# A change to a kernel

A Trainium2 kernel in raw Bass. Each change is traced through the code before it is run; then its result is given, and at the end why.

## The inputs

From the reference program:

~~~python
kernel_name = 'mk_adj_preln_d4_adj_r2_9f3f6d'
~~~

The reference program's inputs, by name, type and shape:

~~~text
x: float32 [8, 1024, 64]
adj: float32 [1024, 1024]
L0_gnn_H: float32 [1024, 64]
L0_gnn_W: float32 [64, 64]
L0_gnn_W_ind: float32 [64, 64]
L0_gnn_a_node: float32 [64]
L0_gnn_a_gn: float32 [64]
L0_gnn_a_ge: float32 [64]
L0_gnn_fcW: float32 [64, 128]
L0_gnn_fcb: float32 [128]
L0_gnn_av: float32 [128]
L1_gnn_W: float32 [64, 64]
L1_gnn_a: float32 [128]
L2_gnn_net_params: float32 [8192]
L3_gnn_Wh: float32 [8, 64, 128]
L3_gnn_bh: float32 [8, 128]
L3_gnn_W_out: float32 [1024, 64]
L3_gnn_b_out: float32 [64]
~~~

## The kernel

This version passes the check below. Parts that the changes do not touch are left out, as marked.

~~~python
from contextlib import ExitStack, contextmanager
import concourse.bass as bass
from concourse import mybir
ALU = mybir.AluOpType
ACT = mybir.ActivationFunctionType
F32 = mybir.dt.float32
F32R = mybir.dt.float32r
BF16 = mybir.dt.bfloat16
AX = mybir.AxisListType.X
P = 128
B, N, F = 8, 1024, 64
NT = N // P
HALF = N // 2
QUARTER = N // 4
HEADS, HID = 8, 128
# ... lines 16 to 20 left out
    def __init__(self, eng, sem, base=0):
        self.eng, self.sem, self.base, self.n = eng, sem, base, 0
# ... lines 23 to 28 left out
    before = nc.snapshot_sems()
# ... lines 30 to 34 left out
def layer_norm(nc, m, name, g):
    with ExitStack() as ctx:
# ... lines 37 to 50 left out
        loaded = nc.alloc_semaphore(name + "_loaded")
# ... lines 52 to 57 left out
        def _(sp):
            sp.wait_ge(cleared, len(g.clear))
            for place, src in g.loads:
                sp.dma_start(place, src).then_inc(loaded, 16)
            sp.wait_ge(loaded, 16 * len(g.loads))
        @block.vector
        def _(dve):
            link = Chain(dve, step)
            for q in range(parts):
                r = slice(q * rp, (q + 1) * rp)
                link(dve.tensor_reduce(mean[:, r], x[:, r, :], AX, ALU.add))
                link(dve.tensor_scalar(mean[:, r], mean[:, r], 1.0 / F, None, ALU.mult))
                dve.tensor_tensor(h[:, r, :], x[:, r, :],
                                  mean[:, r].unsqueeze(2).to_broadcast([P, rp, F]),
                                  ALU.subtract).then_inc(centred, 1)
            for q in range(parts):
                r = slice(q * rp, (q + 1) * rp)
                dve.wait_ge(squared, q + 1)
                ins = dve.tensor_reduce(var[:, r], sq[:, r, :], AX, ALU.add)
                link(ins)
            dve.tensor_scalar(var[:], var[:], 1.0 / F, EPS, ALU.mult, ALU.add).then_inc(var_ready, 1)
# ... lines 79 to 81 left out
            dve.scalar_tensor_tensor(out=h, in0=h, scalar=0.0,
                                     in1=var[:].unsqueeze(2).to_broadcast([P, rows, F]),
                                     op0=ALU.max, op1=ALU.mult)
        @block.scalar
        def _(act):
            for q in range(parts):
                r = slice(q * rp, (q + 1) * rp)
# ... lines 89 to 92 left out
def attention_pipeline(nc, m, ctx, name, vector_tiles):
    a = Mem()
    a.vector_tiles = vector_tiles
    def sb(n, shape, dt=F32):
        return ctx.enter_context(nc.sbuf_tensor(f"{name}_{n}", shape, dt))
    def sem(n):
        return nc.alloc_semaphore(f"{name}_{n}")
# ... lines 100 to 104 left out
    a.row_inv = sb("row_inv", [P, 2, NT])
    a.inv_cols = sb("inv_cols", [P, HALF])
    a.z = sb("z", [P, 2, HALF])
# ... lines 108 to 113 left out
    a.inv_ready = sem("inv_ready")
    a.inv_turned = sem("inv_turned")
    a.inv_copied = sem("inv_copied")
    a.z_ready = sem("z_ready")
    a.z_normed = sem("z_normed")
    return a
def pe_turn(pe, m, a, g, t, first):
    pe.wait_ge(a.exp_ready, g * NT + t + 1)
    for half in range(2):
        if not (first and t == 0):
            pe.wait_ge(a.copied[half], g * NT + t)
        for k in range(4):
            j = half * 4 + k
            ins = pe.transpose(m.ps_turn[:, half, k * P:(k + 1) * P],
                               a.weights[:, t % 3, j * P:(j + 1) * P], m.ident[:])
        ins.then_inc(a.turned[half], 1)
def pe_inverse_rows(pe, m, a, g, par):
    pe.wait_ge(a.inv_ready, g + 1)
    for t in range(NT):
        side, col = t // 2 % 2, t // 4 * QUARTER + t % 2 * P
        ins = pe.matmul(m.ps_misc[side * F:(side + 1) * F, 1, col:col + P],
                        a.row_inv[:, par, t:t + 1].to_broadcast([P, F]), m.ident[:],
                        start=True, stop=True)
    ins.then_inc(a.inv_turned, 1)
def pe_values(pe, m, a, g, half, js, values):
# ... lines 139 to 141 left out
    for j in js:
        for side in range(2):
            i = half * HALF + side * QUARTER
# ... lines 145 to 147 left out
    if half == 1 and js[-1] == NT - 1:
        ins.then_inc(a.z_ready, 1)
# ... lines 150 to 153 left out
def dve_mask(dve, m, a, g, par, t, scores, mask, first, alone=False):
# ... lines 155 to 159 left out
    dve.tensor_tensor_reduce(a.masked[:, t % 2, :], scores, mask, -1.0, HUGE, ALU.add, ALU.min,
# ... lines 161 to 167 left out
def dve_inverse(dve, m, a, g, par):
    dve.wait_ge(a.exp_ready, g * NT + NT)
    dve.reciprocal(a.row_inv[:, par, :], a.row_sum[:, par, :]).then_inc(a.inv_ready, 1)
def dve_normalise(dve, m, a, g, par):
    dve.wait_ge(a.z_ready, g + 1)
    dve.wait_ge(a.inv_copied, g + 1)
    dve.tensor_tensor(a.z[:, par, :], m.ps_misc[:, 0, :], a.inv_cols[:], ALU.mult)\
       .then_inc(a.z_normed, 1)
def act_exp(act, m, a, g, par, t, first):
# ... lines 177 to 179 left out
    act.activation(a.weights[:, t % 3, :], a.masked[:, t % 2, :], ACT.Exp, scale=-1.0,
# ... lines 181 to 193 left out
def split(nc, ctx, name, shape):
    return (ctx.enter_context(nc.sbuf_tensor(name + "_hi", shape, F32R)),
            ctx.enter_context(nc.sbuf_tensor(name + "_lo", shape, F32R)))
def empty_rows(nc, m):
    with ExitStack() as ctx:
# ... lines 199 to 212 left out
        def _(dve):
# ... lines 214 to 220 left out
            dve.tensor_scalar(sign[:], top[:], 0.0, -1.0, ALU.is_gt, ALU.mult).then_inc(found, 1)
            dve.wait_ge(found, 2)
            dve.wait_ge(counted, 1)
            dve.scalar_tensor_tensor(out=m.row_scale[:], in0=m.ps_score[:, 0, 0:NT * B]
                                     .rearrange("p (t b) -> p t b", b=B), scalar=0.0,
                                     in1=sign[:], op0=ALU.is_gt, op1=ALU.mult)
            dve.wait_ge(turned, 1)
            dve.tensor_scalar(m.marks[:], m.ps_score[:, 1, :], ZERO_COL, None, ALU.mult)
        @block.tensor
        def _(pe):
# ... lines 231 to 237 left out
            for t in range(NT):
                ins = pe.matmul(m.ps_score[:, 1, t * P:(t + 1) * P], zero[:, t, :], m.ident[:],
                                start=True, stop=True)
            ins.then_inc(turned, 1)
def last_attention(nc, m, w, d, x_saved):
    name = "hid"
    HEAD_UNITS = B * HEADS
    UNITS = HEAD_UNITS + B
    TILES = UNITS * NT
    Q = 32
    NB = N // Q
    RING = 4
    with ExitStack() as ctx:
        def sb(n, shape, dt=F32):
            return ctx.enter_context(nc.sbuf_tensor(f"{name}_{n}", shape, dt))
        def sem(n):
            return nc.alloc_semaphore(f"{name}_{n}")
# ... lines 255 to 263 left out
        row_inv = sb("row_inv", [P, 2, NT])
        inv_cols = sb("inv_cols", [P, P, NT])
        z = sb("z", [P, N])
        hidden = sb("hidden", [P, N])
        share = sb("share", [P, HALF])
        inv_rows = nc.dram_tensor("hid_inv_rows", (2, P, NT), F32).ap()
        row_space = nc.dram_tensor("hid_row_space", (2 * B, N, F), F32).ap()
        mark_rows = nc.dram_tensor("hid_mark_rows", (B, N), F32).ap()
        masks = sb("masks", [P, 2, N], BF16)
        x_in = wz[:].rearrange("p h d -> p (h d)").rearrange("p (k t f) -> p k t f", k=2, f=F)
        col_mask = sb("col_mask", [P, 2, N], BF16)
        col_flag = sb("col_flag", [P, B, NT], BF16)
# ... lines 276 to 283 stand in the diff
        gram_split = sem("gram_split")
        x_copied = sem("x_copied")
        rows_loaded = sem("rows_loaded")
        out_rows_loaded = sem("out_rows_loaded")
        weights_loaded = sem("weights_loaded")
        rows_saved = sem("rows_saved")
# ... lines 290 to 305 left out
        z_ready = sem("z_ready")
        z_normed = sem("z_normed")
        inv_ready = sem("inv_ready")
# ... lines 309 to 311 left out
        hidden_read = sem("hidden_read")
        hidden_done = sem("hidden_done")
        out_ready = sem("out_ready")
        out_taken = sem("out_taken")
        out_added = sem("out_added")
        rows_turned = sem("rows_turned")
        rows_back = sem("rows_back")
        flag_step = sem("flag_step")
        flags_ready = sem("flags_ready")
# ... lines 321 to 329 stand in the diff
        stored = sem("stored")
        def wide(lo):
            return m.ps_low[:, lo:lo + 2, :].rearrange("p a n -> p (a n)")
        def y_banks(g):
            return 0 if g == 0 else 2
        def prep_bank(n, k):
            return k if n == 0 else 1
        def batch_of(g):
            return g // HEADS if g < HEAD_UNITS else g - HEAD_UNITS
        def turn_back(p):
            if p % HEADS == 2 and HEADS < p < HEAD_UNITS + HEADS:
                return p // HEADS - 1
            return None
# ... lines 343 to 360 stand in the diff
                             allow_slow_non_contiguous=True).then_inc(col_stored, 16)
            def spread_flags(b):
# ... lines 363 to 368 stand in the diff
            def load_x(b):
                if b >= 2:
# ... lines 371 to 376 stand in the diff
            def store(b):
                sp.wait_ge(final_ready, b + 1)
                sp.dma_start(d["out"][:, :, b, :], x_in[:, b % 2, :, :]).then_inc(stored, 16)
            def load_marks(b):
                sp.dma_start(m.marks[:], mark_rows[b].rearrange("(a n) -> a n", a=1).to_broadcast([P, N]))\
                  .then_inc(marks_loaded, 16)
            sp.dma_start(mark_rows, m.marks[0:B, :]).then_inc(marks_stored, 16)
            for place, src in w.loads:
                sp.dma_start(place, src).then_inc(weights_loaded, 16)
# ... lines 386 to 395 stand in the diff
                    if g:
                        sp.wait_ge(z_normed, g)
                    sp.dma_start(inv_cols[:].rearrange("p i t -> p (i t)"),
                                 inv_rows[g % 2].rearrange("(a p) t -> a (p t)", a=1).to_broadcast([P, N]))\
                        .then_inc(inv_spread, 16)
                if g % HEADS == HEADS - 3 and g // HEADS + 1 < B:
                    sp.wait_ge(y_split, g + 3)
                    load_marks(g // HEADS + 1)
# ... lines 404 to 420 stand in the diff
                if HEAD_UNITS <= g < UNITS:
                    load_x(g - HEAD_UNITS)
                if HEAD_UNITS - 3 <= g < UNITS - 3:
                    spread_flags(g - HEAD_UNITS + 3)
            sp.wait_ge(stored, 16 * B)
        @block.tensor
        def _(pe):
            def turn_rows(n, part, bank):
                for k in range(4):
                    t = 4 * part + k
                    for c in range(2):
                        ins = pe.matmul(m.ps_low[c * F:(c + 1) * F, bank, k * P:(k + 1) * P],
                                        m.h[:, t, n, :], m.ident[:], start=True, stop=True)
                return ins
            def rows_of_out(b):
                pe.wait_ge(out_added, (HEADS - 1) * (b + 1))
                for t in range(NT):
                    c, k = t // 2, t % 2
                    ins = pe.matmul(m.ps_low[k * F:(k + 1) * F, 1, c * P:(c + 1) * P], m.h[:, t, b, :],
                                    m.ident[:], start=True, stop=True)
                ins.then_inc(rows_turned, 1)
            def project(g):
                if g >= HEAD_UNITS:
                    pe.wait_ge(rows_back, g - HEAD_UNITS + 1)
# ... lines 445 to 448 left out
                for half in range(2):
                    for k in range(2):
                        ins = pe.matmul(m.ps_low[:, y_banks(g) + half, :], gram[k][:, g % HEADS, :],
                                        xs[:, g // HEADS % 2, half * HALF:(half + 1) * HALF],
                                        start=(k == 0), stop=(k == 1))
                ins.then_inc(y_ready, 1)
            def score(i):
# ... lines 456 to 462 left out
                for half in range(2):
                    for k in range(2):
                        ins = pe.matmul(m.ps_score[:, i % 2, half * HALF:(half + 1) * HALF],
                                        xs[:, batch_of(g) % 2, t * P:(t + 1) * P],
                                        y[g % 2][k][:, half * HALF:(half + 1) * HALF],
                                        start=(k == 0), stop=(k == 1))
                ins.then_inc(scores_ready, 1)
            def values(g, part):
                if part == 0:
                    if g >= HEAD_UNITS:
                        pe.wait_ge(out_rows_loaded, 16 * P // Q * (g - HEAD_UNITS + 1))
                    elif g % HEADS == 0:
                        pe.wait_ge(rows_loaded, 16 * P // Q * (g // HEADS + 1))
                    pe.wait_ge(tile_turned, (g + 1) * NT)
                    if g:
                        pe.wait_ge(hidden_read, g)
                    if g + 2 < UNITS:
                        pe.wait_ge(y_copied, g + 3)
                for b in range(part * NB // 4, (part + 1) * NB // 4):
                    c = b % 2
                    for a in range(P // Q):
                        ins = pe.matmul(m.ps_low[c * F:(c + 1) * F, a, 0:NT * Q],
                                        x_rep[a * Q:(a + 1) * Q, batch_of(g) % 2, b, :],
                                        weights_t[a * Q:(a + 1) * Q, g % 2, b, :, :],
# ... lines 487 to 489 left out
            def head_out(g):
                pe.wait_ge(z_normed, g + 1)
                if g:
                    pe.wait_ge(out_taken, g)
                for half in range(2):
                    ins = pe.matmul(m.ps_low[:, half, :], wz[:, g % HEADS, :],
# ... lines 496 to 509 stand in the diff
                pe.wait_ge(z_ready, g + 2)
                for half in range(2):
                    ins = pe.matmul(m.ps_low[half * F:(half + 1) * F, 0, :], wo[:, g % HEADS, :],
                                    hidden[:, half * HALF:(half + 1) * HALF],
                                    start=True, stop=True)
                ins.then_inc(out_ready, 1)
# ... lines 516 to 519 left out
            for h in range(HEADS):
# ... lines 521 to 523 left out
                pe.matmul(m.ps_low[:, h % 2, 0:P], w2, w2, start=True, stop=True).then_inc(gram_ready, 1)
# ... lines 525 to 529 left out
            for g in range(UNITS + 2):
                n, u = g // HEADS + 1, g % HEADS
                for t in range(NT):
                    if g * NT + t + 2 < TILES:
                        score(g * NT + t + 2)
                    if t == 0:
                        if n < B and u in (4, 5):
                            pe.wait_ge(x_split, 2 * n + u - 3)
                        if g and turn_back(g - 1) is not None:
                            pe.wait_ge(rows_back, turn_back(g - 1) + 1)
# ... lines 540 to 543 left out
                    if 2 <= t < 6 and 1 <= g <= UNITS:
                        values(g - 1, t - 2)
                    if t == 6 and n < B and u in (3, 4):
                        pe.wait_ge(z_ready, g)
                        turn_rows(n, u - 3, prep_bank(n, u - 3)).then_inc(x_turned, 1)
                    if t == 6 and turn_back(g) is not None:
                        pe.wait_ge(z_ready, g)
                        rows_of_out(turn_back(g))
                    if t == 6 and 2 <= g < HEAD_UNITS + 2:
                        project_out(g - 2)
                    if t == 7 and g + 2 < UNITS:
                        if g:
                            pe.wait_ge(z_ready, g)
# ... lines 557 to 560 left out
        def _(dve):
            def split_rows(n, part):
                dve.wait_ge(x_hi_ready, 2 * n + part + 1)
                cols = slice(part * HALF, (part + 1) * HALF)
                dve.tensor_tensor(xs[F:P, n % 2, cols], m.ps_low[F:P, prep_bank(n, part), :],
                                  xs[F:P, n % 2, cols], ALU.subtract).then_inc(x_split, 1)
            def find_largest(b):
                dve.wait_ge(rows_back, b + 1)
                dve.tensor_reduce(largest[:, b, :], m.h[:, :, b, :], AX, ALU.max, apply_absolute_value=True)\
                   .then_inc(flag_step, 1)
            def build_mask(i):
                b, t = i // NT - HEAD_UNITS, i % NT
                if t == 0:
                    dve.wait_ge(col_spread, 16 * (b + 1))
# ... lines 575 to 578 left out
            def mask_tile(i):
# ... lines 580 to 583 left out
                if g < HEAD_UNITS:
                    mask, scale = m.mask[:, t, :], m.row_scale[:, t, g // HEADS:g // HEADS + 1]
                else:
                    b = g - HEAD_UNITS
                    dve.wait_ge(mask_built, b * NT + t + 1)
                    mask, scale = masks[:, t % 2, :], row_flag[:, b, t:t + 1]
                dve.tensor_tensor_reduce(ring[:, i % RING, :], m.ps_score[:, i % 2, :], mask, scale, HUGE,
                                         ALU.add, ALU.min,
                                         neg_max[:, g % 2, t:t + 1]).then_inc(masked_ready, 1)
            def turn_tile(i):
                g, t = i // NT, i % NT
                dve.wait_ge(exp_ready, i + 1)
                if t == 0 and g >= 2:
                    dve.wait_ge(values_ready, g - 1)
                dve.transpose(weights_t[:, g % 2, :, t, :],
                              ring[:, i % RING, :].rearrange("p (b j) -> p b j", j=Q)).then_inc(tile_turned, 1)
            def leaky(g):
                dve.wait_ge(hidden_read, g + 1)
# ... lines 602 to 610 stand in the diff
                dve.wait_ge(gram_hi, h + 1)
                dve.tensor_tensor(gram[1][:, h, :], m.ps_low[:, h % 2, 0:P], gram[0][:, h, :],
                                  ALU.subtract).then_inc(gram_split, 1)
            dve.wait_ge(x_copied, 16)
            mask_tile(0)
            mask_tile(1)
            for g in range(UNITS + 2):
                n, u = g // HEADS + 1, g % HEADS
                for t in range(NT):
# ... lines 620 to 626 left out
                    if t == 1 and 1 <= g <= UNITS:
# ... lines 628 to 630 left out
                    if t == 1 and g and turn_back(g - 1) is not None:
                        find_largest(turn_back(g - 1))
# ... lines 633 to 635 left out
        def _(act):
            def round_rows(n, part):
                act.wait_ge(x_turned, 2 * n + part + 1)
                act.copy(xs[:, n % 2, part * HALF:(part + 1) * HALF],
                         m.ps_low[:, prep_bank(n, part), :]).then_inc(x_hi_ready, 1)
            def round_y(g):
# ... lines 642 to 645 left out
                if g >= HEAD_UNITS:
                    act.copy(xs[0:F, g % 2, :], m.ps_low[0:F, 2:4, :].rearrange("p a n -> p (a n)"))
# ... lines 648 to 654 left out
            def exp_tile(i):
                g, t = i // NT, i % NT
                act.wait_ge(masked_ready, i + 1)
                act.activation(ring[:, i % RING, :], ring[:, i % RING, :], ACT.Exp, scale=-1.0,
                               bias=neg_max[:, g % 2, t:t + 1],
                               accum_out=row_sum[:, g % 2, t:t + 1]).then_inc(exp_ready, 1)
            def copy_z(g):
# ... lines 662 to 664 left out
                act.copy(z[:].rearrange("p (t a j) -> p a t j", t=NT, a=P // Q),
                         m.ps_low[:, :, 0:NT * Q].rearrange("p a (t j) -> p a t j", j=Q)).then_inc(z_ready, 1)
            def activate(g):
# ... lines 668 to 670 left out
                act.activation(hidden[:], wide(0), ACT.Identity, bias=bias[:, g % HEADS:g % HEADS + 1])\
                   .then_inc(hidden_read, 1)
            def final_activate(g):
                b = g - HEAD_UNITS
                act.wait_ge(hidden_ready, g + 1)
                act.wait_ge(out_ready, HEAD_UNITS)
# ... lines 677 to 684 stand in the diff
                if adds > 0:
                    act.wait_ge(out_added, adds)
                if g % HEADS == 0:
                    act.copy(m.h[:, :, g // HEADS, :], m.ps_low[:, 0, :].rearrange("p (t f) -> p t f", f=F))\
                        .then_inc(out_taken, 1)
                else:
                    act.copy(share[:], m.ps_low[:, 0, :]).then_inc(out_taken, 1)
            def take_rows(b):
                act.wait_ge(rows_turned, b + 1)
                act.copy(m.h[:, :, b, :].rearrange("p (h c) f -> p h c f", h=2),
                         m.ps_low[:, 1, :].rearrange("p (c h f) -> p h c f", h=2, f=F)).then_inc(rows_back, 1)
            round_rows(0, 0)
            round_rows(0, 1)
            for h in range(HEADS):
                act.wait_ge(gram_ready, h + 1)
                act.copy(gram[0][:, h, :], m.ps_low[:, h % 2, 0:P]).then_inc(gram_hi, 1)
# ... lines 701 to 703 left out
            for g in range(UNITS + 2):
                n, u = g // HEADS + 1, g % HEADS
                for t in range(NT):
                    if g < UNITS:
                        exp_tile(g * NT + t)
                    if t == 0 and g + 1 < UNITS:
# ... lines 710 to 714 left out
                    if t == 3 and HEAD_UNITS <= g + 1 < UNITS:
                        copy_lo(g + 1)
                    if t == 6 and 1 <= g <= UNITS:
# ... lines 718 to 720 left out
                    if t == 6 and turn_back(g) is not None:
                        take_rows(turn_back(g))
                    if t == 6 and n < B and u in (3, 4):
                        round_rows(n, u - 3)
                    if t == 7 and g + 2 < UNITS:
                        round_y(g + 2)
        @block.gpsimd
        def _(pool):
            def split_y(g):
                pool.wait_ge(y_copied, g + 1)
                pool.wait_ge(y_hi, g + 1)
                if g >= HEAD_UNITS:
                    pool.tensor_tensor(y[g % 2][1][:], y_wide[:], y[g % 2][0][:], ALU.subtract)\
# ... lines 734 to 737 left out
                pool.tensor_tensor(y_wide[:], y_wide[:], y[g % 2][0][:], ALU.subtract).then_inc(y_lo, 1)
                pool.wait_ge(y_lo, g + 1)
                pool.tensor_tensor(y[g % 2][1][:], y_wide[:], m.marks[:], ALU.add).then_inc(y_split, 1)
            def normalise(g):
                pool.wait_ge(z_ready, g + 1)
                pool.wait_ge(inv_spread, 16 * (g + 1))
                rows = z[:].rearrange("p (t i) -> p t i", t=NT)
                pool.tensor_tensor(rows, rows, inv_cols[:].rearrange("p i t -> p t i"), ALU.mult)\
                    .then_inc(z_normed, 1)
            def add_out(g):
                if g % HEADS == 0:
                    return
                adds = g - g // HEADS - 1
                pool.wait_ge(out_taken, g + 1)
                if adds > 0:
                    pool.wait_ge(out_added, adds)
# ... lines 754 to 768 stand in the diff
                    .then_inc(flags_ready, 1)
                pool.tensor_scalar(row_flag[:, b, :], largest[:, b, :], 0.0, -1.0, ALU.is_gt, ALU.mult)\
                    .then_inc(flags_ready, 1)
            def add_x(g):
                b = g - HEAD_UNITS
                link = Chain(pool, final_step, b)
                pool.wait_ge(hidden_read, g + 1)
                pool.wait_ge(x_in_loaded, 16 * (b + 1))
# ... lines 777 to 794 stand in the diff
def project(nc, m, ctx, name, weight, width, dests):
    turned = ctx.enter_context(nc.sbuf_tensor(name + "_turned", [P, B // 2, N], F32))
    ready = nc.alloc_semaphore(name + "_ready")
    copied = nc.alloc_semaphore(name + "_copied")
    done = nc.alloc_semaphore(name + "_done")
    taken = [nc.alloc_semaphore(f"{name}_taken{i}") for i in range(2)]
    with ExitStack() as inner:
# ... lines 802 to 804 left out
        def _(pe):
            for q in range(B // 2):
                if q >= 2:
                    pe.wait_ge(copied, q - 1)
                for t in range(NT):
                    ins = pe.transpose(m.ps_score[:, q % 2, t * P:(t + 1) * P],
                                       m.h[:, t, 2 * q:2 * q + 2, :].rearrange("p a f -> p (a f)"),
                                       m.ident[:])
# ... lines 813 to 842 left out
def mix(nc, m, ctx, name, values, finish, act_finish=None):
# ... lines 844 to 848 left out
    with ExitStack() as inner:
# ... lines 850 to 869 left out
        def _(dve):
            for t in range(NT):
                dve.wait_ge(rounded, t + 1)
                dve.tensor_tensor(lo[:, t, :], values(t), hi[:, t, :], ALU.subtract).then_inc(parted, 1)
# ... lines 874 to 876 left out
class Weights:
    def __init__(self, nc, ctx, name):
        self.nc, self.ctx, self.name, self.clear, self.loads = nc, ctx, name, [], []
    def buffer(self, n, shape):
        return self.ctx.enter_context(self.nc.sbuf_tensor(f"{self.name}_{n}", shape, F32))
# ... lines 882 to 935 left out
def graph_layer(nc, m, g):
    with ExitStack() as ctx:
        for r in range(2):
            with ExitStack() as part:
# ... lines 940 to 942 left out
                def finish(dve, t, ps):
# ... lines 944 to 947 left out
                    return dve.scalar_tensor_tensor(out=x, in0=ps, scalar=0.0, in1=x,
                                                    op0=ALU.max, op1=ALU.add)
                mix(nc, m, part, f"gl{r}_m", lambda t: zw[:, t, :, :].rearrange("p b f -> p (b f)"), finish)
def graph_attention_layer(nc, m, g):
    name = "gat"
    with ExitStack() as ctx:
        def sb(n, shape, dt=F32):
            return ctx.enter_context(nc.sbuf_tensor(f"{name}_{n}", shape, dt))
        def sem(n):
            return nc.alloc_semaphore(f"{name}_{n}")
# ... lines 958 to 961 left out
        with ExitStack() as prep:
# ... lines 963 to 966 left out
            def _(pe):
                rows = w_rows[:].rearrange("o a f -> o (a f)")
                pe.matmul(m.ps_misc[:, 0, 0:P], rows, a_cols[:, 1:2].to_broadcast([F, P]),
# ... lines 970 to 973 left out
            def _(dve):
# ... lines 975 to 977 left out
                for k in range(2):
                    half = slice(k * F, (k + 1) * F)
# ... lines 980 to 987 left out
        z_exp = sb("z_exp", [P, HALF])
# ... lines 989 to 998 left out
        def _(pe):
# ... lines 1000 to 1014 left out
            for u in range(B):
# ... lines 1016 to 1028 left out
                if u:
                    pe.wait_ge(a.z_normed, u)
# ... lines 1031 to 1036 left out
        def _(act):
# ... lines 1038 to 1047 left out
            def exp_z(u):
                act.wait_ge(a.z_normed, u + 1)
# ... lines 1050 to 1072 left out
        def _(dve):
# ... lines 1074 to 1084 left out
            def add(u):
# ... lines 1086 to 1110 left out
def hypergraph_layer(nc, m, g):
    name = "hyp"
    EN = F
    with ExitStack() as ctx:
        def sb(n, shape, dt=F32):
            return ctx.enter_context(nc.sbuf_tensor(f"{name}_{n}", shape, dt))
# ... lines 1117 to 1120 left out
        ones = sb("ones", [P, P])
# ... lines 1122 to 1138 left out
        with ExitStack() as part:
            def psb(n, shape, dt=F32):
                return part.enter_context(nc.sbuf_tensor(f"{name}_{n}", shape, dt))
            def sem(n):
                return nc.alloc_semaphore(f"{name}_{n}")
# ... lines 1144 to 1156 left out
            def _(pe):
# ... lines 1158 to 1163 left out
                for half in range(2):
                    cols = slice(half * HALF, (half + 1) * HALF)
# ... lines 1166 to 1170 left out
                for half in range(2):
                    cols = slice(half * HALF, (half + 1) * HALF)
# ... lines 1173 to 1203 left out
        with ExitStack() as part:
# ... lines 1205 to 1208 left out
            def psb(n, shape, dt=F32):
                return part.enter_context(nc.sbuf_tensor(f"{name}_{n}", shape, dt))
            def sem(n):
                return nc.alloc_semaphore(f"{name}_{n}")
# ... lines 1213 to 1224 left out
            def _(pe):
                def spread_scores(b):
                    if b >= 2:
                        pe.wait_ge(copied, b - 1)
                    for half in range(2):
                        cols = slice(half * HALF, (half + 1) * HALF)
# ... lines 1231 to 1289 left out
            def _(dve):
# ... lines 1291 to 1300 left out
                def scale(b):
                    dve.wait_ge(summed, b + 1)
                    dve.tensor_scalar(edge_rows[:, b, :], m.ps_misc[:, b % 2, 0:F],
                                      row_sum[:, b:b + 1], None, ALU.mult).then_inc(scaled, 1)
# ... lines 1305 to 1321 left out
        with ExitStack() as part:
            def psb(n, shape, dt=F32):
                return part.enter_context(nc.sbuf_tensor(f"{name}_{n}", shape, dt))
            def sem(n):
                return nc.alloc_semaphore(f"{name}_{n}")
# ... lines 1327 to 1330 left out
            hidden = psb("hidden", [P, B, P])
# ... lines 1332 to 1387 left out
            def _(dve):
# ... lines 1389 to 1393 left out
                dve.tensor_copy(rows_t[:].rearrange("p (a b) e -> p a (b e)", a=2),
                                m.ps_score[0:F, :, 0:HALF]).then_inc(copied, 1)
                dve.tensor_copy(elus_t[:].rearrange("p (a b) e -> p a (b e)", a=2),
                                m.ps_score[0:F, :, HALF:N]).then_inc(copied, 1)
# ... lines 1398 to 1414 left out
        with ExitStack() as part:
            def psb(n, shape, dt=F32):
                return part.enter_context(nc.sbuf_tensor(f"{name}_{n}", shape, dt))
            def sem(n):
                return nc.alloc_semaphore(f"{name}_{n}")
# ... lines 1420 to 1424 left out
            share = psb("share", [P, 4, B * F])
# ... lines 1426 to 1449 left out
            def _(pe):
                with pe.Fori(0, slot_count(pe)) as k:
# ... lines 1452 to 1456 left out
                    def row_pair(t):
                        pe.wait_ge(rows_taken, k * NT + max(t + 1, 3))
                        row, away = row_banks(t)
                        cols = slice(t * P, (t + 1) * P)
# ... lines 1461 to 1476 left out
            def _(act):
                with act.Fori(0, slot_count(act)) as k:
                    act.wait_ge(beta_asked, k + 1)
                    act.activation(beta[:], beta[:], ACT.Exp, scale=-1.0).then_inc(beta_exped, 1)
# ... lines 1481 to 1506 left out
            def _(dve):
# ... lines 1508 to 1515 left out
                with dve.Fori(0, slot_count(dve)) as k:
                    link = Chain(dve, step, 2 + k * steps)
                    dve.wait_ge(small_ready, k + 1)
                    dve.tensor_tensor(beta[:], small[:, :, B:2 * B], gate[:], ALU.add).then_inc(beta_asked, 1)
                    dve.wait_ge(coef_taken, k + 1)
                    link(dve.tensor_tensor(coef[:], small[:, :, 0:B], best[:], ALU.subtract))
                    dve.scalar_tensor_tensor(out=coef[:], in0=coef[:], scalar=0.0,
                                             in1=linked[:].unsqueeze(2).to_broadcast([P, NT, B]),
                                             op0=ALU.min, op1=ALU.mult).then_inc(coef_asked, 1)
# ... lines 1525 to 1527 left out
                    def scale_away(t):
# ... lines 1529 to 1531 left out
                        dve.tensor_tensor(by_batch(diff[:, t % 2, :]), by_batch(row_banks(t)[1]),
                                          along(beta, t), ALU.mult).then_inc(diff_ready, 1)
# ... lines 1534 to 1567 left out
def mix_pair(nc, m, name, neighbours, coef_sum, fc_w, fc_b, av):
    with ExitStack() as ctx:
        def sb(n, shape, dt=F32):
            return ctx.enter_context(nc.sbuf_tensor(f"{name}_{n}", shape, dt))
        def sem(n):
            return nc.alloc_semaphore(f"{name}_{n}")
# ... lines 1574 to 1584 left out
        def _(pe):
# ... lines 1586 to 1606 left out
            for b in range(B):
                q = b // 2
                for s in range(2):
# ... lines 1610 to 1613 left out
                    for half in range(2):
                        cols = slice(half * HALF, (half + 1) * HALF)
# ... lines 1616 to 1625 left out
        def _(act):
# ... lines 1627 to 1634 left out
            act.activation(first[:], first[:], ACT.Exp, scale=-1.0).then_inc(exped, 1)
        @block.vector
        def _(dve):
# ... lines 1638 to 1652 left out
            for b in range(B):
# ... lines 1654 to 1659 left out
                dve.tensor_tensor(apart[:, b % 2, :], tanhs[:, b % 2, 0, :], tanhs[:, b % 2, 1, :],
                                  ALU.subtract).then_inc(parted, 1)
# ... lines 1662 to 1674 left out
def load(nc, m, d):
    with ExitStack() as ctx:
# ... lines 1677 to 1680 left out
        def _(sp):
            for t in range(0, NT, 4):
                sp.dma_start(m.x[:, t:t + 4], d["x"][:, t:t + 4]).then_inc(x_loaded, 16)
            sp.wait_ge(x_loaded, 16 * (NT // 4))
        @block.gpsimd
        def _(pool):
            pool.memset(m.ident[:], 0.0).then_inc(zeroed, 1)
# ... lines 1688 to 1690 left out
def prepare_graph(nc, m, adj):
    with ExitStack() as ctx:
# ... lines 1693 to 1712 left out
        def _(dve):
            for t in range(NT):
                dve.tensor_scalar(m.mask[:, t, :], adj[:, t, :], 0.0, NEG, ALU.is_le, ALU.mult)
            dve.tensor_reduce(m.deg_inv[:], adj[:], AX, ALU.add).then_inc(summed, 1)
# ... lines 1717 to 1720 left out
def four_layers(nc, d, stages=None):
    with ExitStack() as ctx:
        m = Mem()
        def sb(n, shape, dt=F32):
            return ctx.enter_context(nc.sbuf_tensor(n, shape, dt))
# ... lines 1726 to 1729 left out
        m.ident = sb("ident", [P, P])
# ... lines 1731 to 1733 left out
        m.ps_low = ctx.enter_context(nc.psum_tensor("ps_low", [P, 4, HALF], F32))
# ... lines 1735 to 1798 left out
~~~

## The check

Each version is built for the chip and then run in the instruction-level simulator with its race detector on. The run must end, and the outputs must be finite and agree with the reference within bounds. A version can fail by a data race, a semaphore race, a deadlock, NaN or inf, wrong values, a read of memory that it has not written, or a refusal by the build. The simulator fills memory that was never written with NaN and refuses most reads of bytes that still belong to an earlier tile.

## Change 1, to the kernel above

~~~diff
--- before.py
+++ after.py
@@ -276,8 +276,10 @@
         row_flag = sb("row_flag", [P, B, NT])
         largest = sb("largest", [P, B, NT])
         fold = sb("fold", [P, F])
-        ones = sb("ones", [P, P], F32R)
-        out_bias = sb("out_bias", [P, F], F32R)
+        out_bias = sb("out_bias", [P, F])
+        shifted = sb("shifted", [P, NT, F])
+        inv_high = sb("inv_high", [P, 2, NT])
+        inv_low = sb("inv_low", [P, 2, NT])
         col_rows = nc.dram_tensor("hid_col_rows", (B, N), BF16).ap()
         gram_ready = sem("gram_ready")
         gram_hi = sem("gram_hi")
@@ -321,9 +323,11 @@
         col_stored = sem("col_stored")
         col_spread = sem("col_spread")
         mask_built = sem("mask_built")
-        bias_cleared = sem("bias_cleared")
         bias_loaded = sem("bias_loaded")
-        bias_ready = sem("bias_ready")
+        rows_shifted = sem("rows_shifted")
+        shifted_saved = sem("shifted_saved")
+        inv_step = sem("inv_step")
+        scales_ready = sem("scales_ready")
         x_in_loaded = sem("x_in_loaded")
         final_step = sem("final_step")
         final_ready = sem("final_ready")
@@ -343,18 +347,22 @@
         block = ctx.enter_context(nc.Block())
         @block.sync
         def _(sp):
-            def load_rows(k, loaded):
-                sp.dma_start(row_space[k].rearrange("(t p) f -> p t f", p=P), m.h[:, :, k % B, :])\
+            def load_rows(n):
+                sp.dma_start(row_space[n].rearrange("(t p) f -> p t f", p=P), m.h[:, :, n, :])\
                   .then_inc(rows_saved, 16)
-                sp.wait_ge(rows_saved, 16 * (k + 1))
+                sp.wait_ge(rows_saved, 16 * (n + 1))
+                replicate(n, rows_loaded)
+            def replicate(k, loaded):
                 for a in range(P // Q):
                     sp.dma_start(x_rep[a * Q:(a + 1) * Q, k % 2, :, :],
                                  row_space[k].rearrange("(b c) f -> c b f", c=Q)).then_inc(loaded, 16)
+            def save_shifted(b):
+                sp.wait_ge(rows_shifted, b + 1)
+                sp.dma_start(row_space[B + b].rearrange("(t p) f -> p t f", p=P), shifted[:])\
+                  .then_inc(shifted_saved, 16)
             def load_bias():
-                sp.wait_ge(bias_cleared, 1)
-                for k in range(2):
-                    sp.dma_start(share[k * Q:k * Q + 1, 0:F],
-                                 d["L3_gnn_b_out"].rearrange("(a f) -> a f", a=1)).then_inc(bias_loaded, 16)
+                sp.dma_start(out_bias[:], d["L3_gnn_b_out"].rearrange("(a f) -> a f", a=1).to_broadcast([P, F]))\
+                  .then_inc(bias_loaded, 16)
             def store_flags(b):
                 sp.wait_ge(flags_ready, 2 * b + 2)
                 sp.dma_start(col_rows[b].rearrange("(t p) -> p t", p=P), col_flag[:, b, :],
@@ -363,6 +371,8 @@
                 sp.wait_ge(col_stored, 16 * (b + 1))
                 if b >= 2:
                     sp.wait_ge(mask_built, (b - 1) * NT)
+                if b:
+                    sp.wait_ge(col_spread, 16 * b)
                 sp.dma_start(col_mask[:, b % 2, :],
                              col_rows[b].rearrange("(a n) -> a n", a=1).to_broadcast([P, N]))\
                     .then_inc(col_spread, 16)
@@ -371,6 +381,8 @@
                     sp.wait_ge(stored, 16 * (b - 1))
                 else:
                     sp.wait_ge(hidden_ready, HEAD_UNITS)
+                if b:
+                    sp.wait_ge(x_in_loaded, 16 * b)
                 sp.dma_start(x_in[:, b % 2, :, :],
                              x_saved.rearrange("p (t b f) -> p t b f", b=B, f=F)[:, :, b, :])\
                     .then_inc(x_in_loaded, 16)
@@ -386,10 +398,10 @@
             sp.dma_start(x_saved, m.x[:].rearrange("p t b f -> p (t b f)")).then_inc(x_copied, 16)
             sp.wait_ge(marks_stored, 16)
             load_marks(0)
-            load_rows(0, rows_loaded)
+            load_rows(0)
             load_bias()
             for g in range(UNITS + 2):
-                if g < UNITS:
+                if g < HEAD_UNITS:
                     sp.wait_ge(inv_ready, g + 1)
                     sp.dma_start(inv_rows[g % 2], row_inv[:, g % 2, :]).then_inc(inv_stored, 16)
                     sp.wait_ge(inv_stored, 16 * (g + 1))
@@ -404,17 +416,19 @@
                 if g % HEADS == 1 and g // HEADS + 1 < B:
                     if g >= HEADS:
                         sp.wait_ge(values_ready, g - 1)
-                    load_rows(g // HEADS + 1, rows_loaded)
+                    load_rows(g // HEADS + 1)
                 if g == HEAD_UNITS - 4:
-                    sp.wait_ge(rows_back, 1)
+                    sp.wait_ge(shifted_saved, 16)
                     sp.wait_ge(values_ready, HEAD_UNITS - HEADS)
-                    load_rows(B, out_rows_loaded)
+                    replicate(B, out_rows_loaded)
                 if HEAD_UNITS <= g < UNITS - 1:
                     b = g - HEAD_UNITS + 1
-                    sp.wait_ge(rows_back, b + 1)
+                    sp.wait_ge(shifted_saved, 16 * (b + 1))
                     sp.wait_ge(values_ready, g)
-                    load_rows(B + b, out_rows_loaded)
+                    sp.wait_ge(out_rows_loaded, 16 * P // Q * b)
+                    replicate(B + b, out_rows_loaded)
                 if g and turn_back(g - 1) is not None:
+                    save_shifted(turn_back(g - 1))
                     store_flags(turn_back(g - 1))
                 if g >= HEAD_UNITS + 2:
                     store(g - HEAD_UNITS - 2)
@@ -496,14 +510,11 @@
                                     z[:, half * HALF:(half + 1) * HALF], start=True, stop=True)
                 ins.then_inc(hidden_ready, 1)
             def final_rows(g):
-                pe.wait_ge(bias_ready, 2)
-                pe.wait_ge(z_normed, g + 1)
+                pe.wait_ge(z_ready, g + 1)
                 pe.wait_ge(out_taken, HEAD_UNITS)
-                pe.matmul(m.ps_low[:, 0, :], ones[:],
-                          out_bias[:].unsqueeze(1).to_broadcast([P, NT, F]), start=True, stop=False)
                 for t in range(NT):
                     ins = pe.matmul(m.ps_low[:, 0, t * F:(t + 1) * F], z[:, t * P:(t + 1) * P], fold[:],
-                                    start=False, stop=(t == NT - 1))
+                                    start=True, stop=True)
                 ins.then_inc(hidden_ready, 1)
             def project_out(g):
                 pe.wait_ge(hidden_done, g + 1)
@@ -602,9 +613,17 @@
                 dve.scalar_tensor_tensor(out=hidden[:], in0=hidden[:], scalar=0.01, in1=hidden[:],
                                          op0=ALU.mult, op1=ALU.max).then_inc(hidden_done, 1)
             def invert(g):
-                if g >= 2:
+                if g >= HEAD_UNITS + 2:
+                    dve.wait_ge(hidden_read, g - 1)
+                elif g >= 2:
                     dve.wait_ge(inv_stored, 16 * (g - 1))
                 dve.reciprocal(row_inv[:, g % 2, :], row_sum[:, g % 2, :]).then_inc(inv_ready, 1)
+                if g >= HEAD_UNITS:
+                    dve.wait_ge(inv_ready, g + 1)
+                    dve.tensor_scalar(inv_high[:, g % 2, :], row_inv[:, g % 2, :], 0.99, None, ALU.mult)\
+                       .then_inc(scales_ready, 1)
+                    dve.tensor_scalar(inv_low[:, g % 2, :], row_inv[:, g % 2, :], 0.01, None, ALU.mult)\
+                       .then_inc(scales_ready, 1)
             split_rows(0, 0)
             split_rows(0, 1)
             for h in range(HEADS):
@@ -677,8 +696,14 @@
                 act.wait_ge(out_added, (HEADS - 1) * B)
                 if b:
                     act.wait_ge(final_ready, b)
-                act.activation(hidden[:, 0:HALF], m.ps_low[:, 0, :], ACT.Relu, scale=0.99)
-                act.activation(share[:], m.ps_low[:, 0, :], ACT.Identity, scale=0.01).then_inc(hidden_read, 1)
+                act.wait_ge(scales_ready, 2 * b + 2)
+                for t in range(NT):
+                    cols = slice(t * F, (t + 1) * F)
+                    act.activation(hidden[:, cols], m.ps_low[:, 0, cols], ACT.Relu,
+                                   scale=inv_high[:, g % 2, t:t + 1])
+                    ins = act.activation(share[:, cols], m.ps_low[:, 0, cols], ACT.Identity,
+                                         scale=inv_low[:, g % 2, t:t + 1])
+                ins.then_inc(hidden_read, 1)
             def take_out(g):
                 act.wait_ge(out_ready, g + 1)
                 adds = g - (g + HEADS - 1) // HEADS
@@ -754,15 +779,14 @@
                 out = m.h[:, :, g // HEADS, :]
                 pool.tensor_tensor(out, out, share[:].rearrange("p (t f) -> p t f", f=F), ALU.add)\
                     .then_inc(out_added, 1)
-            def spread_bias():
-                pool.tensor_scalar(ones[:], m.ident[:], 0.0, 1.0, ALU.mult, ALU.add)
-                pool.tensor_tensor(fold[:], m.ident[:, 0:F], m.ident[:, F:P], ALU.add)
-                pool.wait_ge(bias_loaded, 32)
-                pool.tensor_copy(out_bias[:], share[:, 0:F]).then_inc(bias_ready, 1)
-                pool.wait_ge(bias_ready, 1)
-                pool.tensor_tensor(out_bias[Q:2 * Q, :], share[Q:2 * Q, 0:F], out_bias[Q:2 * Q, :], ALU.subtract)\
-                    .then_inc(bias_ready, 1)
-                pool.wait_ge(bias_ready, 2)
+            def shift_rows(b):
+                if b == 0:
+                    pool.wait_ge(bias_loaded, 16)
+                else:
+                    pool.wait_ge(shifted_saved, 16 * b)
+                pool.wait_ge(rows_back, b + 1)
+                pool.tensor_tensor(shifted[:], m.h[:, :, b, :], out_bias[:].unsqueeze(1).to_broadcast([P, NT, F]),
+                                   ALU.add).then_inc(rows_shifted, 1)
             def find_empty(b):
                 pool.wait_ge(flag_step, b + 1)
                 pool.tensor_scalar(col_flag[:, b, :], largest[:, b, :], 0.0, NEG, ALU.is_equal, ALU.mult)\
@@ -777,18 +801,17 @@
                 x = x_in[:, b % 2, :, :].rearrange("p t f -> p (t f)")
                 link(pool.tensor_tensor(x, x, share[:], ALU.add))
                 pool.tensor_tensor(x, x, hidden[:, 0:HALF], ALU.add).then_inc(final_ready, 1)
-            pool.memset(share[:, 0:F], 0.0).then_inc(bias_cleared, 1)
+            pool.tensor_tensor(fold[:], m.ident[:, 0:F], m.ident[:, F:P], ALU.add)
             split_y(0)
             for g in range(UNITS + 2):
                 if g + 1 < UNITS:
                     split_y(g + 1)
-                if g == 1:
-                    spread_bias()
                 if g >= HEAD_UNITS + 2:
                     add_x(g - 2)
                 if g and turn_back(g - 1) is not None:
+                    shift_rows(turn_back(g - 1))
                     find_empty(turn_back(g - 1))
-                if 1 <= g <= UNITS:
+                if 1 <= g <= HEAD_UNITS:
                     normalise(g - 1)
                 if 2 <= g < HEAD_UNITS + 2:
                     add_out(g - 2)
~~~

### Trace

1. The diff in order.
 - Buffers: `ones` goes; `out_bias` becomes F32 `[P, F]`; `shifted`, `inv_high` and `inv_low` are new.
 - Semaphores: `bias_cleared` and `bias_ready` go; `rows_shifted`, `shifted_saved`, `inv_step` and `scales_ready` are new.
 - SP: `load_rows` is split into save and `replicate`; `save_shifted` is new; `load_bias` becomes a broadcast; `spread_flags` and `load_x` wait on their own earlier DMA; the inverse round trip stops at HEAD_UNITS.
 - PE: `final_rows` drops the bias matmul and waits `z_ready`.
 - DVE: `invert` makes the two scales.
 - ACT: `final_activate` works per tile with pointer scales.
 - Pool: `shift_rows` replaces `spread_bias`; `normalise` stops at unit 63; `fold` is built first.

2. Arithmetic. Is adding the bias before the attention equal to adding it afterwards? ACT takes `row_sum` from the same exps that weigh the rows, so the normalised weights sum to 1 and sum(w·(x+b))/sum(w) = out + b. `final_rows` puts row i of tile t on partition i, columns `t*F:(t+1)*F`, and `row_inv[:, slot, t]` is the inverse of the sum for that partition and tile. Scale `0.99*inv` is positive, so Relu(scale·z) = 0.99·relu(z·inv), and the Identity gives 0.01·z·inv. The sum is the leaky value. `largest` still reads the unshifted `m.h`, as the flags need. The values agree.

3. PSUM of `final_rows`. Eight matmuls each with `start=True` go to bank 0. The Trainium skill's PSUM page says the first flag clears bits over the bank, not data, and the column ranges 0-63, 64-127, … 448-511 are disjoint with nothing accumulated across them. Bank 0 was last read by `copy_z(g)`, whose completion is `z_ready` g+1, exactly the new wait. `out_taken` 64 closes the earlier `take_out` reads.

4. `z_normed` now stops at 64. Who waits beyond that? SP's wait sits inside `if g < HEAD_UNITS`; `head_out` runs `wz[:, g % HEADS, :]` for head units; `final_rows` no longer uses it. The waits of `copy_z` (662 to 664) are left out. The old code needed that copy to follow PE's read of z, which `normalise` alone cannot show; nothing printed makes it depend on `z_normed`. SP spreads 64 times and `normalise` takes units 0 to 63 at pool g=1..64, so those counts match.

5. `invert` slots. g=64 waits `inv_stored` 16*63, meaning the stores of units 0..62 are done and slot 0 is free. g=65 waits 16*64, the last store that exists. g=66 waits `hidden_read` 65, so `final_activate(64)` has read slot 0 of the scales. g=71 waits 70, unit 69. The reads of `row_inv` by `tensor_scalar` come after `dve.wait_ge(inv_ready, g + 1)`, whose only incrementer is the reciprocal before it. The DVE read-after-write is therefore semaphored, as the Trainium skill's VectorE page requires.

6. Can `invert` deadlock? `values(g, 0)` waits `hidden_read` g, and runs at PE trip g+1, t=2. So unit g-2 was already activated before the values of unit g-1, one trip earlier than `invert(g)` is needed. `final_activate(64)` waits `scales_ready` 2, given by `invert(64)`, which itself needs only `inv_stored` and the exps of unit 64. At unit 71 it waits 16, the total of 8 × 2. The call site of `invert` is partly left out, but the old SP loop waited `inv_ready` for every unit, so all 72 are made. No loop closes.

7. `shift_rows` and `save_shifted`. `turn_back` gives b=0 at p=10 and b=7 at p=66, so both run at g=11, 19, … 67. Pool at g=11 waits `bias_loaded` 16 (one DMA now, count 16) and `rows_back` 1, from ACT at trip 10. At g=19 it waits `shifted_saved` 16 before overwriting `shifted`. At g=67 it waits 112. Could Pool and SP block each other? SP at trip 11 waits `z_normed` 11 at that trip, which Pool gives after `shift_rows(0)`; `shift_rows(0)` needs nothing from SP's trip 11. SP then reaches `save_shifted(0)` with `rows_shifted` 1 already coming. Saves are chained through Pool, so at most one is in flight on `shifted_saved`.

8. `replicate`. At g=60 it waits `shifted_saved` 16 and `values_ready` 56: batch 6, the last user of `x_rep` slot 0, is finished. At g=64, b=1: 32, `values_ready` 64, `out_rows_loaded` 64, slot 1. At g=70, b=7: 128, `values_ready` 70, `out_rows_loaded` 448. The save for b=7 is issued at g=67, before that. The DRAM read follows a full completion count, as the DMA page of the Trainium skill requires.

9. Does removing the inverse waits leave shared DMA semaphores ambiguous after g=64? `out_rows_loaded` is now awaited before the next four DMAs; `col_spread` and `x_in_loaded` likewise with `16 * b`. `stored`: `load_x(b)` at g=64+b waits 16*(b-1), right after `store(b-2)`, so only one store is pending; `store(6)` and `store(7)` meet only the final 128. `col_stored`: store 6 is at g=59, store 7 alone at g=67. `spread_flags(6)` at g=67 needs 112; the seven earlier stores precede the full `inv_stored` waits of g=60..63. Store completion is not FIFO per issuing engine by the DMA page. But the early `col_stored` waits of the version that passes run with the same DMAs and same order up to g=63; the change does not thin anything there. A small doubt stays at trip 67, where store 7 could supply increments for an unfinished store 6 that has had eight trips to land.

10. `fold` has no increment of its own. PE first reads it at unit 64. Pool then runs `split_y` with `y_split` and 64 `normalise` calls; PE waits `z_normed` 64 in `head_out(63)`. Each Q7 core takes Pool instructions in order, and completion of a later instruction needs all eight cores, so `fold` is complete. `m.ident` is filled in an earlier block.

11. `share` and `hidden`. The memset and bias DMA into `share` are gone; its first write is `take_out`, its first read `add_out` after `out_taken`. In `final_activate` the waits `out_ready` 64, `out_added` 56 and `final_ready` b are retained, so Pool's and PE's reads are closed. The single increment is on the last of 16 activations, and ScalarE's queue is strict FIFO.

12. Legality. ACTIVATE takes `[128,1]` pointer scales, and F32 `inv_high[:, s, t:t+1]` is one. Pool touches only SBUF. The bias DMA is F32 to F32, no cast, and covers all 128 partitions. `row_space` has 2*B slots and the saves use 8..15. Space grows by under 2 KiB per partition; the total cannot be formed. `inv_step` is unused.

13. Weighing. No certain fault appears. The riskiest new access is ACT's read of the two-slot scales while DVE refills them; `dve.wait_ge(hidden_read, g - 1)` closes the refill and `act.wait_ge(scales_ready, 2 * b + 2)` the read. What remains is a possible ambiguity on DMA counts and the left-out waits of `copy_z`. The forecast is a pass.

Verdict before the run: it passes the check (chance of passing: 85 in 100).

### Result

The version passed the check. It also gave the right result on a Trainium2 chip.

## Why change 1 passed

A near version failed with a semaphore race:

~~~text
SemaphoreRace: DVE (I-23066) waits for semaphore $140 hid_col_spread >= 48, which can be met by SP (I-6185) (incremented it to 48) and also by SP (I-6196) (incremented it to 64): on hardware the wait may pass after either.
~~~

From that version to this one:

~~~diff
--- before.py
+++ after.py
@@ -372,4 +372,6 @@
                 if b >= 2:
                     sp.wait_ge(mask_built, (b - 1) * NT)
+                if b:
+                    sp.wait_ge(col_spread, 16 * b)
                 sp.dma_start(col_mask[:, b % 2, :],
                              col_rows[b].rearrange("(a n) -> a n", a=1).to_broadcast([P, N]))\
@@ -380,4 +382,6 @@
                 else:
                     sp.wait_ge(hidden_ready, HEAD_UNITS)
+                if b:
+                    sp.wait_ge(x_in_loaded, 16 * b)
                 sp.dma_start(x_in[:, b % 2, :, :],
                              x_saved.rearrange("p (t b f) -> p t b f", b=B, f=F)[:, :, b, :])\
@@ -422,4 +426,5 @@
                     sp.wait_ge(shifted_saved, 16 * (b + 1))
                     sp.wait_ge(values_ready, g)
+                    sp.wait_ge(out_rows_loaded, 16 * P // Q * b)
                     replicate(B + b, out_rows_loaded)
                 if g and turn_back(g - 1) is not None:
~~~

The easiest place to break is `col_spread`, one semaphore for all eight spread DMAs. `spread_flags(b)` runs at g = 61 + b, so b=2 is issued at trip 63 and b=3 at trip 64. The wait `sp.wait_ge(mask_built, (b - 1) * NT)` at b=3 asks for 16, which shows only spreads 0 and 1 landed.

Spread 2 may still be in flight when spread 3 starts, and `dve.wait_ge(col_spread, 16 * (b + 1))` for b=2 waits for 48. The near version's message shows this pair: 48 "can be met by" one SP DMA that counts to 48 and by another that counts to 64.

The added `if b:` with `sp.wait_ge(col_spread, 16 * b)` holds spread 3 until 48 is reached, so no later DMA can fill the earlier count. The Trainium skill's DMA page gives the same rule: two DMAs in flight sharing a semaphore can satisfy a wait before the first has landed.

The older kernel lacked this line. There SP issued the inverse store and waited on `inv_stored` between spreads; likely that ordered them for the checker. The change stops that at `if g < HEAD_UNITS:`.

The trace in hindsight. The forecast was right. Step 9 decided it: it asked what losing the inverse waits does to shared counts and closed `col_spread` with `16 * b`. Step 13 ranked the scale slots riskiest instead.

Step 9 is false in "with the same DMAs and same order up to g=63": `save_shifted` now precedes `store_flags` at trips 11 to 59, and at g=60 the row save before `replicate` is gone.

The `col_stored` doubt at trip 67 did not trip the checker, and the one chip run was right.

Step 3 is false for unit 64 in saying that `copy_z(g)` was the last reader of bank 0: `project_out(63)` waits for `z_ready` 65, so `take_out(63)` reads the bank after `copy_z(64)`; the kept wait on `out_taken` 64 covers that read.

Step 4 rested on the left-out waits of `copy_z`, and step 6 on the left-out call of `invert`. The run ended, so neither hangs.

To carry over. When a change removes a per-iteration DMA round trip, check each other DMA stream on that queue that counts on one semaphore: where a wait asks for less than the final count, the DMA that would pass that count must be ordered after that wait or after the increments that it counts.
